# A change to a kernel

A Trainium2 kernel in Tile for eight cores. Each change is traced through the code before it is run; then its result is given, and at the end why.

## The inputs

From the reference program:

~~~python
kernel_name = 'mk_adj_preln_d2_adj_512_a450c2'
def setup_float32(seed: int = 0):
    np.random.seed(seed)
    _w = jnp.asarray
    def _rec_inputs():
        import jax
        import jax.numpy as jnp
        _gk = jax.random.key(0)
        x = -0.0002928 + 1 * jax.random.normal(jax.random.fold_in(_gk, 1), (128, 128, 512), jnp.float32)
        _a = jax.random.bernoulli(jax.random.fold_in(_gk, 2), 0.03125, (128, 128, 128))
        _a = jnp.logical_or(_a, jnp.swapaxes(_a, -1, -2))
        _a = jnp.logical_or(_a, jnp.eye(128, dtype=bool))
        _af = _a.astype(jnp.float32)
        _af = _af * jax.random.uniform(jax.random.fold_in(_gk, 3), (128, 128, 128), jnp.float32, 0.05, 1)
        adj = _af
        _nm = jnp.ones((128, 128), dtype=bool)
        nodemask = jnp.where(_nm, 1.0, 0.0).astype(jnp.float32)
        return x, adj, nodemask
    x, adj, nodemask = _rec_inputs()
    def _L0_gnn_setup():
        import jax, jax.numpy as jnp
        import numpy as np
        B, N, DIN, DOUT, K = (4, 2048, 512, 512, 3)
        key = jax.random.key(0)
        ks = jax.random.split(key, 8)
        X = jax.random.normal(ks[0], (B, N, DIN), dtype=jnp.float32)
        A = jax.random.uniform(ks[1], (B, N, N), dtype=jnp.float32)
        Wv = jax.random.normal(ks[2], (DIN, DOUT), dtype=jnp.float32) * 0.02
        bv = jax.random.normal(ks[3], (DOUT,), dtype=jnp.float32) * 0.02
        aw = jax.random.normal(ks[4], (2 * DOUT, 1), dtype=jnp.float32) * 0.05
        ab = jax.random.normal(ks[5], (1,), dtype=jnp.float32) * 0.05
        Wk = jax.random.normal(ks[6], (K, DIN, DOUT), dtype=jnp.float32) * 0.02
        bk = jax.random.normal(ks[7], (K, DOUT), dtype=jnp.float32) * 0.02
        return {'X': X, 'A': A, 'Wv': Wv, 'bv': bv, 'aw': aw, 'ab': ab, 'Wk': Wk, 'bk': bk}
    _L0_gnn_all = _L0_gnn_setup()
    _L0_gnn_in = {k: v for k, v in _L0_gnn_all.items() if k in ('Wv', 'bv', 'aw', 'ab', 'Wk', 'bk', )}
    del _L0_gnn_all
    def _L1_gnn_setup():
        import jax, jax.numpy as jnp
        import numpy as np
        B, N, IN_DIM, ATT_DIM = (2, 8192, 512, 512)
        key = jax.random.key(0)
        k1, k2, k3, k4 = jax.random.split(key, 4)
        X = jax.random.normal(k1, (B, N, IN_DIM), dtype=jnp.float32)
        adj = jax.random.uniform(k2, (B, N, N), dtype=jnp.float32)
        mask = jnp.ones((B, N), dtype=jnp.float32)
        Wqk = jax.random.normal(k3, (IN_DIM, 2 * ATT_DIM), dtype=jnp.float32) / np.sqrt(IN_DIM)
        Wv = jax.random.normal(k4, (IN_DIM, IN_DIM), dtype=jnp.float32) / np.sqrt(IN_DIM)
        return {'X': X, 'adj': adj, 'mask': mask, 'Wqk': Wqk, 'Wv': Wv}
    _L1_gnn_all = _L1_gnn_setup()
    _L1_gnn_in = {k: v for k, v in _L1_gnn_all.items() if k in ('Wqk', 'Wv', )}
    del _L1_gnn_all
    return {
        "x": x,
        "adj": adj,
        "nodemask": nodemask,
        "L0_gnn_Wv": _L0_gnn_in["Wv"],
        "L0_gnn_bv": _L0_gnn_in["bv"],
        "L0_gnn_aw": _L0_gnn_in["aw"],
        "L0_gnn_ab": _L0_gnn_in["ab"],
        "L0_gnn_Wk": _L0_gnn_in["Wk"],
        "L0_gnn_bk": _L0_gnn_in["bk"],
        "L1_gnn_Wqk": _L1_gnn_in["Wqk"],
        "L1_gnn_Wv": _L1_gnn_in["Wv"],
    }
def setup_inputs():
    return {k: jnp.asarray(v).astype(jnp.bfloat16) for k, v in setup_float32(0).items()}
~~~

## The kernel

This version passes the check below.

~~~python
from contextlib import ExitStack
from concourse import bass, mybir
from concourse.libnrt import ArmIdentity, PhysicalAddress, get_dma_mask_from_physical
from concourse.masks import make_identity
BF = mybir.dt.bfloat16
F32 = mybir.dt.float32
ALU = mybir.AluOpType
ACT = mybir.ActivationFunctionType
AX = mybir.AxisListType
ET = mybir.EngineType
NB = 16
D = 512
KC = D // 128
LN_EPS = 1e-5
INV_SCALE = 1.0 / (512.0 ** 0.5)
GN = 2
GROUPS = [(2 * i, 2) for i in range(7)] + [(14, 1), (15, 1)]
WAVES = [(2 * i, 2) for i in range(6)] + [(b, 1) for b in range(12, 16)]
DRAM_WAVES = 2
def input_shard_spec():
    c = ("core_a", "core_b", "hbm")
    return {
        "x": (c, None, None),
        "adj": (c, None, None),
        "nodemask": (c, None),
    }
def _phys_by_logical():
    phys = {}
    for k in range(512):
        a = ArmIdentity(k, n=512)
        phys[(a.node_id_4, a.logical)] = a.pa.phys
    return phys
class St:
    pass
def kernel(tc, ins, outs):
    nc = tc.nc
    x_d, adj_d, mask_d = ins["x"], ins["adj"], ins["nodemask"]
    out_d = outs[0]
    NG = len(GROUPS)
    with ExitStack() as es:
        def pool(name, bufs, **kw):
            return es.enter_context(tc.tile_pool(name=name, bufs=bufs, **kw))
        const = pool("const", 1)
        work = pool("work", 2)
        accp = pool("acc", 4, space=bass.MemoryType.PSUM)
        trp = pool("trp", 2, space=bass.MemoryType.PSUM)
        smp = pool("smp", 2, space=bass.MemoryType.PSUM)
        dpool = pool("dland", 1, space=bass.MemoryType.DRAM)
        recv = [const.tile([128, 7, n, D], BF, name=f"recv{i}") if i >= DRAM_WAVES else
                dpool.tile([7, n, 128, D], BF, name=f"recv{i}") for i, (s, n) in enumerate(WAVES)]
        Mt = const.tile([128, KC, 8, 64], BF, name="Mt")
        cc = es.enter_context(tc.collective(
            replica_groups=[list(range(8))], shared_outs=[r[:] for r in recv] + [Mt[:]], sems=len(WAVES) + 1))
        xt = const.tile([128, NB, D], BF, name="xt")
        adj = const.tile([128, NB, 128], BF, name="adj")
        adjm = const.tile([128, NB, 128], BF, name="adjm")
        maskr = const.tile([GN, NG, 128], BF, name="maskr")
        wk = [const.tile([128, KC, D], BF, name=f"wk{i}") for i in range(3)]
        wv0 = const.tile([128, KC, D], BF, name="wv0")
        wq = const.tile([128, KC, D], BF, name="wq")
        wks = const.tile([64, D], BF, name="wks")
        wv1 = const.tile([128, KC, D], BF, name="wv1")
        rows = const.tile([12, 128], BF, name="rows")
        bk = const.tile([128, 3, D], BF, name="bk")
        abt = const.tile([128, 1], BF, name="abt")
        wview = lambda w: w.rearrange("(k p) c -> p k c", p=128)
        bview = lambda t, a, b: t[a:b, :, :].rearrange("b i d -> i b d")
        sp, aq = nc.sync, nc.scalar
        sp.dma_start(out=xt[:, 0, :], in_=x_d[0, :, :])
        sp.dma_start(out=xt[:, 1, :], in_=x_d[1, :, :])
        aq.dma_start(out=rows[0:8, :], in_=ins["L0_gnn_aw"][:, :].rearrange("(r c) o -> r (c o)", c=128))
        sp.dma_start(out=wv0[:], in_=wview(ins["L0_gnn_Wv"][:, :]))
        aq.dma_start(out=rows[8:12, :], in_=ins["L0_gnn_bv"][:].rearrange("(r c) -> r c", c=128))
        sp.dma_start(out=wk[2][:], in_=wview(ins["L0_gnn_Wk"][2, :, :]))
        aq.dma_start(out=abt[:], in_=ins["L0_gnn_ab"][:].partition_broadcast(128))
        sp.dma_start(out=adj[:, 0:4, :], in_=bview(adj_d, 0, 4))
        sp.dma_start(out=wq[:], in_=wview(ins["L1_gnn_Wqk"][:, 0:D]))
        spid = nc.sync.partition_id()
        sp.dma_start(out=wks[:], in_=ins["L1_gnn_Wqk"][bass.ds(spid * 64, 64), D:2 * D])
        sp.dma_start(out=xt[:, 2:4, :], in_=bview(x_d, 2, 4))
        sp.dma_start(out=wk[1][:], in_=wview(ins["L0_gnn_Wk"][1, :, :]))
        sp.dma_start(out=wk[0][:], in_=wview(ins["L0_gnn_Wk"][0, :, :]))
        sp.dma_start(out=bk[:], in_=ins["L0_gnn_bk"][:, :].partition_broadcast(128))
        sp.dma_start(out=xt[:, 4:6, :], in_=bview(x_d, 4, 6))
        sp.dma_start(out=adjm[:], in_=mask_d[:, :].partition_broadcast(128))
        sp.dma_start(out=wv1[:], in_=wview(ins["L1_gnn_Wv"][:, :]))
        sp.dma_start(out=xt[:, 6:10, :], in_=bview(x_d, 6, 10))
        sp.dma_start(out=adj[:, 4:, :], in_=bview(adj_d, 4, NB))
        sp.dma_start(out=xt[:, 10:NB, :], in_=bview(x_d, 10, NB))
        for g, (s, n) in enumerate(GROUPS):
            sp.dma_start(out=maskr[0:n, g, :], in_=mask_d[s:s + n, :])
        ident = const.tile([128, 128], BF, name="ident")
        make_identity(nc, ident[:])
        mhalf = const.tile([128, 4], F32, name="mhalf")
        nc.gpsimd.memset(mhalf[:], -0.5)
        identf = const.tile([128, 128], F32, name="identf")
        awbv = const.tile([128, 12], BF, name="awbv")
        u = const.tile([128, KC, 2], BF, name="u")
        c0 = const.tile([128, 2], F32, name="c0")
        bsum = const.tile([128, D], F32, name="bsum")
        bs = lambda b: slice(b * 128, (b + 1) * 128)
        def transpose_w(wt, dst):
            for half in range(2):
                p = trp.tile([128, 2, KC, 128], BF, name="tr")
                for ci in range(2):
                    cch = half * 2 + ci
                    for k in range(KC):
                        nc.tensor.transpose(p[:, ci, k, :], wt[:, k, cch * 128:(cch + 1) * 128], ident[:])
                (nc.scalar.copy if half == 0 else nc.vector.tensor_copy)(
                    dst[:, half * 2:half * 2 + 2, :], p[:].rearrange("p a k c -> p a (k c)"))
        def prep_u1():
            pt = trp.tile([128, 1024], BF, name="tr")
            nc.tensor.transpose(pt[:, 0:12], rows[:, :], ident[0:12, 0:12])
            nc.vector.tensor_copy(awbv[:], pt[:, 0:12])
            wvT = work.tile([128, KC, D], BF, name="wT", bufs=1)
            transpose_w(wv0, wvT)
            return wvT
        def prep_u2(wvT):
            bvb = work.tile([128, KC, 128], BF, name="bvb", bufs=1)
            nc.vector.tensor_copy(bvb[:], awbv[:, 8:12].unsqueeze(2).to_broadcast([128, KC, 128]))
            awr = awbv[:, 0:8].rearrange("p (t k) -> p k t", t=2)
            pu = smp.tile([128, D], F32, name="sm")
            for k in range(KC):
                for c in range(KC):
                    nc.tensor.matmul(pu[:, 2 * k:2 * k + 2], lhsT=wvT[:, c, k * 128:(k + 1) * 128], rhs=awr[:, c, :],
                                     start=(c == 0), stop=(c == KC - 1))
            nc.vector.tensor_copy(u[:].rearrange("p k t -> p (k t)"), pu[:, 0:8])
            pc = smp.tile([128, D], F32, name="sm")
            for t in range(2):
                for c in range(KC):
                    nc.tensor.matmul(pc[:, 0:1], lhsT=bvb[:, c, :], rhs=awbv[:, t * 4 + c:t * 4 + c + 1],
                                     start=(t == 0 and c == 0), stop=(t == 1 and c == KC - 1))
            nc.vector.tensor_tensor(c0[:, 0:1], pc[:, 0:1], abt[:], ALU.add)
            nc.vector.tensor_scalar(c0[:, 1:2], c0[:, 0:1], 0.2, None, ALU.mult)
        def prep_M1():
            wqT = work.tile([128, KC, D], BF, name="wT", bufs=1)
            transpose_w(wq, wqT)
            p = trp.tile([128, KC, 64], BF, name="tr")
            for k in range(KC):
                nc.tensor.transpose(p[:, k, :], wks[:, k * 128:(k + 1) * 128], ident[0:64, 0:64])
            wkT = work.tile([128, KC, 64], BF, name="wksT", bufs=1)
            nc.scalar.copy(wkT[:], p[:])
            return wqT, wkT
        def prep_M2(wqT, wkT):
            p = accp.tile([128, KC, 64], F32, name="acc")
            for k in range(KC):
                for a in range(KC):
                    nc.tensor.matmul(p[:, k, :], lhsT=wqT[:, a, k * 128:(k + 1) * 128], rhs=wkT[:, a, :],
                                     start=(a == 0), stop=(a == KC - 1))
            mine = work.tile([128, KC, 64], BF, name="mine", bufs=1)
            nc.scalar.copy(mine[:], p[:])
            sem = cc.sems[len(WAVES)]
            inc = cc.remote_dma_broadcast_einops(Mt[:], mine[:], remote_sem=sem, repeat="R p k c -> S p k R c")
            cc.wait_inc(sem, inc, acquire=[Mt[:]])
        G = [St() for _ in range(NG)]
        for g, (s, n) in enumerate(GROUPS):
            G[g].s, G[g].n = s, n
            G[g].x = [xt[:, s + b, :] for b in range(n)]
            G[g].x1, G[g].t, G[g].xb, G[g].y, G[g].z = [], [], [], [], []
        def ln_stats(q, b, xin, name):
            if b == 0:
                q.mv = work.tile([128, GN, 2], F32, name=name + "mv")
            st = work.tile([128, 6], F32, name=name + "st", bufs=4)
            nc.vector.bn_stats(st[:], xin)
            nc.vector.bn_aggr(q.mv[:, b, :], st[:])
        def ln_rstd(q, name):
            n = q.n
            q.rstd = work.tile([128, GN], F32, name=name + "rs")
            nc.vector.tensor_scalar(q.rstd[:, 0:n], q.mv[:, 0:n, 1], LN_EPS, None, ALU.add)
            nc.gpsimd.tensor_tensor(q.rstd[:, 0:n], q.rstd[:, 0:n], mhalf[:, 0:n], ALU.pow)
        def ln_norm(q, xin, name):
            hs = []
            for b in range(q.n):
                h = work.tile([128, D], BF, name=name + "h", bufs=4)
                nc.vector.tensor_scalar(h[:], xin[b], q.mv[:, b, 0:1], q.rstd[:, b:b + 1], ALU.subtract, ALU.mult)
                hs.append(h)
            return hs
        def tr(hs, name):
            hT = work.tile([128, KC, GN * 128], BF, name=name + "hT")
            for b in range(len(hs)):
                p = trp.tile([128, KC, 128], BF, name="tr")
                for k in range(KC):
                    nc.tensor.transpose(p[:, k, :], hs[b][:, k * 128:(k + 1) * 128], ident[:])
                nc.scalar.activation(hT[:, :, bs(b)], p[:], ACT.Relu)
            return hT
        def l0_ln1(g):
            q = G[g]
            for b in range(q.n):
                ln_stats(q, b, q.x[b], "a")
            ln_rstd(q, "a")
        def l0_ln2(g):
            G[g].h = ln_norm(G[g], G[g].x, "a")
        def l0_tr(g):
            q = G[g]
            q.hT = []
            for b in range(q.n):
                hT = work.tile([128, KC, 128], BF, name="ahT", bufs=4)
                p = trp.tile([128, KC, 128], BF, name="tr")
                for k in range(KC):
                    nc.tensor.transpose(p[:, k, :], q.h[b][:, k * 128:(k + 1) * 128], ident[:])
                nc.scalar.activation(hT[:], p[:], ACT.Relu)
                q.hT.append(hT)
        def l0_xb(g):
            q = G[g]
            for b in range(q.n):
                xb = work.tile([128, D], F32, name="xb", bufs=4)
                nc.gpsimd.tensor_tensor(xb[:], q.x[b], bsum[:], ALU.add)
                q.xb.append(xb)
        def l0_s(g):
            q = G[g]
            n = q.n
            ps = smp.tile([128, D], F32, name="sm")
            for b in range(n):
                for k in range(KC):
                    nc.tensor.matmul(ps[:, 2 * b:2 * b + 2], lhsT=q.hT[b][:, k, :], rhs=u[:, k, :],
                                     start=(k == 0), stop=(k == KC - 1))
            q.ps = ps
        def l0_s2(g):
            q = G[g]
            n = q.n
            pv = q.ps[:, 0:2 * n].rearrange("p (b t) -> p b t", t=2)
            q.sj = work.tile([128, GN], BF, name="sj")
            nc.vector.tensor_copy(q.sj[:, 0:n], pv[:, :, 0])
            q.si = work.tile([128, 2, GN], F32, name="si")
            nc.vector.tensor_scalar(q.si[:, 0, 0:n], pv[:, :, 1], c0[:, 0:1], None, ALU.add)
            nc.vector.tensor_scalar(q.si[:, 1, 0:n], q.si[:, 0, 0:n], 0.2, None, ALU.mult)
        def l0_pre(g):
            q = G[g]
            n = q.n
            pre = smp.tile([128, 4, 128], F32, name="sm")
            for b in range(n):
                nc.tensor.matmul(pre[:, b, :], lhsT=q.sj[:, b:b + 1].to_broadcast([128, 128]), rhs=ident[:],
                                 start=True, stop=True)
            q.ez = work.tile([128, GN, 128], BF, name="ez")
            q.ez2 = work.tile([128, GN, 128], BF, name="ez2")
            for b in range(n):
                nc.scalar.activation(q.ez[:, b, :], pre[:, b, :], ACT.Exp, bias=q.si[:, 0, b:b + 1])
                nc.scalar.activation(q.ez2[:, b, :], pre[:, b, :], ACT.Exp, bias=q.si[:, 1, b:b + 1], scale=0.2)
        def l0_T(g):
            q = G[g]
            n = q.n
            ez, ez2 = q.ez, q.ez2
            al = work.tile([128, GN, 128], BF, name="al")
            nc.vector.tensor_tensor(ez[:, 0:n, :], ez[:, 0:n, :], ez2[:, 0:n, :], ALU.max)
            rs = work.tile([128, GN], F32, name="rs")
            for b in range(n):
                nc.vector.tensor_tensor_reduce(al[:, b, :], ez[:, b, :], adj[:, q.s + b, :], 1.0, 1e-12,
                                               ALU.mult, ALU.add, rs[:, b:b + 1])
            nc.vector.reciprocal(rs[:, 0:n], rs[:, 0:n])
            q.T = work.tile([128, GN, 128], BF, name="T")
            for b in range(n):
                nc.vector.tensor_scalar(q.T[:, b, :], al[:, b, :], rs[:, b:b + 1], None, ALU.mult)
        def l0_TT(g):
            q = G[g]
            ptt = trp.tile([128, KC, 128], BF, name="tr")
            for b in range(q.n):
                nc.tensor.transpose(ptt[:, b, :], q.T[:, b, :], ident[:])
            q.TT = work.tile([128, GN, 128], BF, name="TT")
            nc.scalar.copy(q.TT[:, 0:q.n, :], ptt[:, 0:q.n, :])
        def l0_Y(g, b):
            q = G[g]
            p = accp.tile([128, D], F32, name="acc")
            for k in range(KC):
                nc.tensor.matmul(p[:], lhsT=q.hT[b][:, k, :], rhs=wk[2][:, k, :], start=(k == 0), stop=(k == KC - 1))
            y = work.tile([128, D], BF, name="y", bufs=4)
            nc.scalar.copy(y[:], p[:])
            q.y.append(y)
        def l0_Z(g, b):
            q = G[g]
            p = accp.tile([128, D], F32, name="acc")
            for k in range(KC):
                nc.tensor.matmul(p[:], lhsT=q.hT[b][:, k, :], rhs=wk[1][:, k, :], start=(k == 0), stop=False)
            nc.tensor.matmul(p[:], lhsT=q.TT[:, b, :], rhs=q.y[b][:], start=False, stop=True)
            z = work.tile([128, D], BF, name="z", bufs=4)
            nc.scalar.copy(z[:], p[:])
            q.z.append(z)
        def l0_H(g, b):
            q = G[g]
            p = accp.tile([128, D], F32, name="acc")
            for k in range(KC):
                nc.tensor.matmul(p[:], lhsT=q.hT[b][:, k, :], rhs=wk[0][:, k, :], start=(k == 0), stop=False)
            nc.tensor.matmul(p[:], lhsT=q.TT[:, b, :], rhs=q.z[b][:], start=False, stop=True)
            t = work.tile([128, D], BF, name="t", bufs=3)
            nc.vector.tensor_tensor(t[:], p[:], q.xb[b][:], ALU.add)
            q.t.append(t)
        def l0_x1(g, b):
            q = G[g]
            x1 = work.tile([128, D], BF, name="x1", bufs=6)
            nc.vector.tensor_tensor(x1[:], q.t[b][:], q.x[b], ALU.max)
            q.x1.append(x1)
            ln_stats(q, b, x1[:], "b")
            if b == q.n - 1:
                ln_rstd(q, "b")
        def l1_norm(g):
            G[g].h2 = ln_norm(G[g], [t[:] for t in G[g].x1], "b")
        def l1_tr(g):
            G[g].h2T = tr(G[g].h2, "b")
        def l1_G(g, half):
            q = G[g]
            w = q.n * 128
            if half == 0:
                q.GT = work.tile([128, KC, GN * 128], BF, name="GT")
            p = accp.tile([128, 2, w], F32, name="acc")
            e0 = half * 2
            for e in range(2):
                for k in range(KC):
                    nc.tensor.matmul(p[:, e, :], lhsT=Mt[:, k, 2 * (e0 + e):2 * (e0 + e) + 2, :].rearrange("p r c -> p (r c)"),
                                     rhs=q.h2T[:, k, 0:w], start=(k == 0), stop=(k == KC - 1))
            nc.scalar.copy(q.GT[:, e0:e0 + 2, 0:w], p[:])
        def l1_S(g):
            q = G[g]
            n = q.n
            pS = smp.tile([128, 4, 128], F32, name="sm")
            for b in range(n):
                for e in range(KC):
                    nc.tensor.matmul(pS[:, b, :], lhsT=q.GT[:, e, bs(b)], rhs=q.h2T[:, e, bs(b)],
                                     start=(e == 0), stop=(e == KC - 1))
            sm = work.tile([128, GN, 128], BF, name="sm_")
            q.w = work.tile([128, GN], F32, name="w")
            for b in range(n):
                nc.vector.tensor_tensor_reduce(sm[:, b, :], pS[:, b, :], adjm[:, q.s + b, :], 1.0, 0.0,
                                               ALU.mult, ALU.add, q.w[:, b:b + 1])
        def l1_pw(g):
            q = G[g]
            n = q.n
            pw = smp.tile([128, D], F32, name="sm")
            nc.tensor.transpose(pw[0:n, 0:128], q.w[:, 0:n], identf[:])
            wr = work.tile([GN, 128], F32, name="wr")
            nc.vector.scalar_tensor_tensor(wr[0:n, :], pw[0:n, 0:128], INV_SCALE, maskr[0:n, g, :], ALU.mult, ALU.mult)
            mx = work.tile([GN, 4], F32, name="mx")
            nc.vector.tensor_reduce(mx[0:n, 0:1], wr[0:n, :], AX.X, ALU.max, negate=True)
            er = work.tile([GN, 128], F32, name="er")
            nc.scalar.activation(er[0:n, :], wr[0:n, :], ACT.Exp, bias=mx[0:n, 0:1], accum_out=mx[0:n, 1:2])
            q.er, q.mx = er, mx
        def l1_sf(g):
            q = G[g]
            n = q.n
            nc.vector.reciprocal(q.mx[0:n, 2:3], q.mx[0:n, 1:2])
            nc.vector.tensor_scalar(q.er[0:n, :], q.er[0:n, :], q.mx[0:n, 2:3], None, ALU.mult)
        def l1_pp(g):
            q = G[g]
            n = q.n
            pp = smp.tile([128, D], F32, name="sm")
            nc.tensor.transpose(pp[:, 0:n], q.er[0:n, :], identf[0:n, 0:n])
            q.p = work.tile([128, GN], F32, name="p")
            nc.vector.tensor_copy(q.p[:, 0:n], pp[:, 0:n])
        def l1_v(g, b):
            q = G[g]
            p = accp.tile([128, D], F32, name="acc")
            for k in range(KC):
                nc.tensor.matmul(p[:], lhsT=q.h2T[:, k, bs(b)], rhs=wv1[:, k, :], start=(k == 0), stop=(k == KC - 1))
            return p
        def l1_out(g, b, p):
            q = G[g]
            nc.vector.scalar_tensor_tensor(q.x[b], p[:], q.p[:, b:b + 1], q.x1[b][:], ALU.mult, ALU.add)
        def sends(g):
            lo, hi = G[g].s, G[g].s + G[g].n
            for wv, (s0, n) in enumerate(WAVES):
                if lo < s0 + n <= hi:
                    send(wv)
        phys_of = _phys_by_logical()
        out_v = out_d[:, :, :].rearrange("(r b) i d -> i r b d", r=8)
        out_f = out_d[:, :, :].rearrange("(r b) i d -> r (b i d)", r=8)
        def send(wv):
            s0, n = WAVES[wv]
            sem = cc.sems[wv]
            sv = xt[:, s0:s0 + n, :]
            for arm in tc.SwitchCoreId([ET.Pool, ET.SP]):
                rank = arm.logical % 8
                if rank == 0:
                    inc = 0
                    for r in range(1, 8):
                        inc += bin(get_dma_mask_from_physical(phys_of[(arm.node_id_4, arm.logical + r)], arm.pa.phys)).count("1")
                    nc.sync.dma_start(out=out_v[:, 0, s0:s0 + n, :], in_=sv)
                    cc.wait_inc(sem, inc, acquire=[recv[wv][:]])
                    if wv < DRAM_WAVES:
                        nc.sync.dma_start(out=out_f[1:8, s0 * 128 * D:(s0 + n) * 128 * D],
                                          in_=recv[wv][:].rearrange("r b i d -> r (b i d)"))
                    else:
                        for b in range(n):
                            nc.sync.dma_start(out=out_v[:, 1:8, s0 + b, :], in_=recv[wv][:, :, b, :])
                else:
                    tgt = phys_of[(arm.node_id_4, arm.logical - rank)]
                    pa = PhysicalAddress.from_phys(tgt, node_id=arm.node_id_4)
                    dst = (recv[wv][rank - 1, :, :, :].rearrange("b i d -> i b d") if wv < DRAM_WAVES
                           else recv[wv][:, rank - 1, :, :])
                    cc.remote_dma(dst, sv, remote_sem=sem, pid=pa.pnc, routing_id=pa.rid,
                                  dma_engine_mask=get_dma_mask_from_physical(arm.pa.phys, tgt))
        def prep_pool():
            nc.gpsimd.tensor_tensor(bsum[:], bk[:, 0, :], bk[:, 1, :], ALU.add)
            nc.gpsimd.tensor_tensor(bsum[:], bsum[:], bk[:, 2, :], ALU.add)
        def prep_adjm(g):
            q = G[g]
            sl = slice(q.s, q.s + q.n)
            nc.gpsimd.tensor_tensor(adjm[:, sl, :], adj[:, sl, :], adjm[:, sl, :], ALU.mult)
        with tc.manual_schedule(engines={ET.PE, ET.DVE, ET.Activation, ET.Pool}):
            def step(g, p, nxs, y=True):
                if y:
                    l0_Y(g, 0)
                    l0_TT(g)
                    l0_Y(g, 1)
                l1_tr(p)
                for nx in nxs:
                    l0_ln1(nx)
                l0_Z(g, 0)
                l1_G(p, 0)
                for nx in nxs:
                    l0_ln2(nx)
                l1_G(p, 1)
                l0_Z(g, 1)
                l1_S(p)
                for nx in nxs:
                    l0_tr(nx)
                l0_H(g, 0)
                l1_pw(p)
                for nx in nxs:
                    l0_s(nx)
                l0_x1(g, 0)
                l1_sf(p)
                for nx in nxs:
                    l0_s2(nx)
                l0_H(g, 1)
                l0_x1(g, 1)
                for nx in nxs:
                    l0_pre(nx)
                v0 = l1_v(p, 0)
                v1 = l1_v(p, 1)
                l1_pp(p)
                for nx in nxs:
                    l0_T(nx)
                l1_norm(g)
                l1_out(p, 0, v0)
                l1_out(p, 1, v1)
                for nx in nxs:
                    l0_xb(nx)
                    prep_adjm(nx)
                sends(p)
            l0_ln1(0)
            l0_ln2(0)
            wvT = prep_u1()
            nc.gpsimd.tensor_copy(identf[:], ident[:])
            l0_tr(0)
            l0_Y(0, 0)
            prep_u2(wvT)
            l0_s(0)
            l0_s2(0)
            l0_Y(0, 1)
            l0_pre(0)
            l0_ln1(1)
            l0_T(0)
            l0_ln2(1)
            mt = prep_M1()
            l0_tr(1)
            prep_M2(*mt)
            l0_s(1)
            l0_s2(1)
            l0_Y(1, 0)
            l0_Y(1, 1)
            l0_TT(0)
            prep_pool()
            l0_xb(0)
            l0_Z(0, 0)
            l0_pre(1)
            l0_Z(0, 1)
            l0_T(1)
            l0_H(0, 0)
            l0_x1(0, 0)
            l0_TT(1)
            l0_H(0, 1)
            l0_x1(0, 1)
            l0_ln1(2)
            l1_norm(0)
            l0_ln2(2)
            prep_adjm(0)
            l0_xb(1)
            prep_adjm(1)
            l0_Z(1, 0)
            l0_Z(1, 1)
            l0_tr(2)
            l0_s(2)
            l0_s2(2)
            l1_tr(0)
            l0_H(1, 0)
            l0_x1(1, 0)
            l1_G(0, 0)
            l0_pre(2)
            l1_G(0, 1)
            l0_H(1, 1)
            l0_T(2)
            l1_S(0)
            l0_x1(1, 1)
            v0 = l1_v(0, 0)
            l1_pw(0)
            v1 = l1_v(0, 1)
            l1_sf(0)
            l1_norm(1)
            l0_xb(2)
            prep_adjm(2)
            l0_Y(2, 0)
            l1_pp(0)
            l1_out(0, 0, v0)
            l1_out(0, 1, v1)
            sends(0)
            l0_TT(2)
            l0_Y(2, 1)
            step(2, 1, [3], y=False)
            step(3, 2, [4])
            step(4, 3, [5])
            step(5, 4, [6])
            step(6, 5, [7, 8])
            A, B, p = 7, 8, 6
            l0_Y(A, 0)
            l0_TT(A)
            l0_Y(B, 0)
            l0_TT(B)
            l0_Z(A, 0)
            l1_tr(p)
            l0_H(A, 0)
            l0_x1(A, 0)
            l1_norm(A)
            l0_Z(B, 0)
            l1_G(p, 0)
            l1_G(p, 1)
            l0_H(B, 0)
            l1_S(p)
            l0_x1(B, 0)
            l1_tr(A)
            v0 = l1_v(p, 0)
            l1_pw(p)
            l1_G(A, 0)
            l1_G(A, 1)
            l1_norm(B)
            l1_sf(p)
            v1 = l1_v(p, 1)
            l1_pp(p)
            l1_out(p, 0, v0)
            l1_out(p, 1, v1)
            sends(p)
            l1_tr(B)
            l1_S(A)
            l1_G(B, 0)
            l1_pw(A)
            l1_G(B, 1)
            l1_sf(A)
            va = l1_v(A, 0)
            l1_S(B)
            l1_pp(A)
            l1_out(A, 0, va)
            sends(A)
            l1_pw(B)
            vb = l1_v(B, 0)
            l1_sf(B)
            l1_pp(B)
            l1_out(B, 0, vb)
            sends(B)
~~~

## The check

Each version is built for the chip and then run in the instruction-level simulator with its race detector on. The run must end, and the outputs must be finite and agree with the reference within bounds. A version can fail by a data race, a semaphore race, a deadlock, NaN or inf, wrong values, a read of memory that it has not written, or a refusal by the build. The simulator fills memory that was never written with NaN and refuses most reads of bytes that still belong to an earlier tile. Tile gives a tile its slot at its first write; tiles of one tag take their slots in the order in which the code first writes them, while other ready work may be reordered; a deadlock over slots is found when the kernel is built. The race detector takes semaphore waits and drains, with what follows from them, as order. Queue order serves between TensorE's matmuls and transposes, except in the row-tile case below; on another engine it does not order a compute instruction's write after an earlier compute instruction's read, whatever the distance. It also counts as data races, when nothing orders them, two engines on one PSUM bank and 32-partition quadrant, reads included; two matmuls from different row tiles of one tiling mode into one bank and quadrant; and two Pool instructions in which different Q7 cores both read or both write the same 16 partitions, the cores being counted from each operand's start partition. A wait on an engine's compute instruction covers its earlier compute instructions. Most reads of SBUF or PSUM bytes last written under another tensor's name are refused, padding included.

## Change 1, to the kernel above

~~~diff
--- before.py
+++ after.py
@@ -67,25 +67,25 @@
         bview = lambda t, a, b: t[a:b, :, :].rearrange("b i d -> i b d")
         sp, aq = nc.sync, nc.scalar
         sp.dma_start(out=xt[:, 0, :], in_=x_d[0, :, :])
+        aq.dma_start(out=rows[0:8, :], in_=ins["L0_gnn_aw"][:, :].rearrange("(r c) o -> r (c o)", c=128))
         sp.dma_start(out=xt[:, 1, :], in_=x_d[1, :, :])
-        aq.dma_start(out=rows[0:8, :], in_=ins["L0_gnn_aw"][:, :].rearrange("(r c) o -> r (c o)", c=128))
+        aq.dma_start(out=rows[8:12, :], in_=ins["L0_gnn_bv"][:].rearrange("(r c) -> r c", c=128))
         sp.dma_start(out=wv0[:], in_=wview(ins["L0_gnn_Wv"][:, :]))
-        aq.dma_start(out=rows[8:12, :], in_=ins["L0_gnn_bv"][:].rearrange("(r c) -> r c", c=128))
         sp.dma_start(out=wk[2][:], in_=wview(ins["L0_gnn_Wk"][2, :, :]))
         aq.dma_start(out=abt[:], in_=ins["L0_gnn_ab"][:].partition_broadcast(128))
-        sp.dma_start(out=adj[:, 0:4, :], in_=bview(adj_d, 0, 4))
+        sp.dma_start(out=xt[:, 2:4, :], in_=bview(x_d, 2, 4))
         sp.dma_start(out=wq[:], in_=wview(ins["L1_gnn_Wqk"][:, 0:D]))
         spid = nc.sync.partition_id()
         sp.dma_start(out=wks[:], in_=ins["L1_gnn_Wqk"][bass.ds(spid * 64, 64), D:2 * D])
-        sp.dma_start(out=xt[:, 2:4, :], in_=bview(x_d, 2, 4))
+        sp.dma_start(out=adj[:, 0:4, :], in_=bview(adj_d, 0, 4))
         sp.dma_start(out=wk[1][:], in_=wview(ins["L0_gnn_Wk"][1, :, :]))
         sp.dma_start(out=wk[0][:], in_=wview(ins["L0_gnn_Wk"][0, :, :]))
+        sp.dma_start(out=xt[:, 4:6, :], in_=bview(x_d, 4, 6))
         sp.dma_start(out=bk[:], in_=ins["L0_gnn_bk"][:, :].partition_broadcast(128))
-        sp.dma_start(out=xt[:, 4:6, :], in_=bview(x_d, 4, 6))
         sp.dma_start(out=adjm[:], in_=mask_d[:, :].partition_broadcast(128))
+        sp.dma_start(out=adj[:, 4:, :], in_=bview(adj_d, 4, NB))
         sp.dma_start(out=wv1[:], in_=wview(ins["L1_gnn_Wv"][:, :]))
         sp.dma_start(out=xt[:, 6:10, :], in_=bview(x_d, 6, 10))
-        sp.dma_start(out=adj[:, 4:, :], in_=bview(adj_d, 4, NB))
         sp.dma_start(out=xt[:, 10:NB, :], in_=bview(x_d, 10, NB))
         for g, (s, n) in enumerate(GROUPS):
             sp.dma_start(out=maskr[0:n, g, :], in_=mask_d[s:s + n, :])
@@ -99,22 +99,21 @@
         c0 = const.tile([128, 2], F32, name="c0")
         bsum = const.tile([128, D], F32, name="bsum")
         bs = lambda b: slice(b * 128, (b + 1) * 128)
-        def transpose_w(wt, dst):
-            for half in range(2):
-                p = trp.tile([128, 2, KC, 128], BF, name="tr")
-                for ci in range(2):
-                    cch = half * 2 + ci
-                    for k in range(KC):
-                        nc.tensor.transpose(p[:, ci, k, :], wt[:, k, cch * 128:(cch + 1) * 128], ident[:])
-                (nc.scalar.copy if half == 0 else nc.vector.tensor_copy)(
-                    dst[:, half * 2:half * 2 + 2, :], p[:].rearrange("p a k c -> p a (k c)"))
-        def prep_u1():
-            pt = trp.tile([128, 1024], BF, name="tr")
+        def transpose_w(wt, dst, half, evac):
+            p = accp.tile([128, 2, KC, 128], BF, name="acc")
+            for ci in range(2):
+                cch = half * 2 + ci
+                for k in range(KC):
+                    nc.tensor.transpose(p[:, ci, k, :], wt[:, k, cch * 128:(cch + 1) * 128], ident[:])
+            evac(dst[:, half * 2:half * 2 + 2, :], p[:].rearrange("p a k c -> p a (k c)"))
+        def prep_rows():
+            pt = smp.tile([128, 1024], BF, name="sm")
             nc.tensor.transpose(pt[:, 0:12], rows[:, :], ident[0:12, 0:12])
             nc.vector.tensor_copy(awbv[:], pt[:, 0:12])
-            wvT = work.tile([128, KC, D], BF, name="wT", bufs=1)
-            transpose_w(wv0, wvT)
-            return wvT
+        def warm(n):
+            p = accp.tile([128, D], F32, name="acc")
+            for i in range(n):
+                nc.tensor.matmul(p[:, 0:128], lhsT=ident[:], rhs=ident[:], start=True, stop=True)
         def prep_u2(wvT):
             bvb = work.tile([128, KC, 128], BF, name="bvb", bufs=1)
             nc.vector.tensor_copy(bvb[:], awbv[:, 8:12].unsqueeze(2).to_broadcast([128, KC, 128]))
@@ -132,15 +131,13 @@
                                      start=(t == 0 and c == 0), stop=(t == 1 and c == KC - 1))
             nc.vector.tensor_tensor(c0[:, 0:1], pc[:, 0:1], abt[:], ALU.add)
             nc.vector.tensor_scalar(c0[:, 1:2], c0[:, 0:1], 0.2, None, ALU.mult)
-        def prep_M1():
-            wqT = work.tile([128, KC, D], BF, name="wT", bufs=1)
-            transpose_w(wq, wqT)
+        def prep_wks():
             p = trp.tile([128, KC, 64], BF, name="tr")
             for k in range(KC):
                 nc.tensor.transpose(p[:, k, :], wks[:, k * 128:(k + 1) * 128], ident[0:64, 0:64])
             wkT = work.tile([128, KC, 64], BF, name="wksT", bufs=1)
             nc.scalar.copy(wkT[:], p[:])
-            return wqT, wkT
+            return wkT
         def prep_M2(wqT, wkT):
             p = accp.tile([128, KC, 64], F32, name="acc")
             for k in range(KC):
@@ -280,6 +277,10 @@
             for k in range(KC):
                 nc.tensor.matmul(p[:], lhsT=q.hT[b][:, k, :], rhs=wk[0][:, k, :], start=(k == 0), stop=False)
             nc.tensor.matmul(p[:], lhsT=q.TT[:, b, :], rhs=q.z[b][:], start=False, stop=True)
+            q.hp = p
+        def l0_t(g, b):
+            q = G[g]
+            p = q.hp
             t = work.tile([128, D], BF, name="t", bufs=3)
             nc.vector.tensor_tensor(t[:], p[:], q.xb[b][:], ALU.add)
             q.t.append(t)
@@ -407,102 +408,114 @@
                 for nx in nxs:
                     l0_ln2(nx)
                 l1_G(p, 1)
+                for nx in nxs:
+                    l0_tr(nx)
                 l0_Z(g, 1)
+                for nx in nxs:
+                    l0_s(nx)
+                    l0_s2(nx)
                 l1_S(p)
-                for nx in nxs:
-                    l0_tr(nx)
                 l0_H(g, 0)
                 l1_pw(p)
-                for nx in nxs:
-                    l0_s(nx)
+                l0_t(g, 0)
+                for nx in nxs:
+                    l0_pre(nx)
                 l0_x1(g, 0)
                 l1_sf(p)
-                for nx in nxs:
-                    l0_s2(nx)
                 l0_H(g, 1)
+                l0_t(g, 1)
                 l0_x1(g, 1)
-                for nx in nxs:
-                    l0_pre(nx)
                 v0 = l1_v(p, 0)
-                v1 = l1_v(p, 1)
-                l1_pp(p)
                 for nx in nxs:
                     l0_T(nx)
                 l1_norm(g)
+                l1_pp(p)
+                v1 = l1_v(p, 1)
                 l1_out(p, 0, v0)
                 l1_out(p, 1, v1)
                 for nx in nxs:
                     l0_xb(nx)
                     prep_adjm(nx)
                 sends(p)
+            warm(28)
             l0_ln1(0)
             l0_ln2(0)
-            wvT = prep_u1()
+            prep_rows()
             nc.gpsimd.tensor_copy(identf[:], ident[:])
+            wvT = work.tile([128, KC, D], BF, name="wT", bufs=1)
+            transpose_w(wv0, wvT, 0, nc.vector.tensor_copy)
             l0_tr(0)
+            transpose_w(wv0, wvT, 1, nc.vector.tensor_copy)
             l0_Y(0, 0)
             prep_u2(wvT)
+            l0_Y(0, 1)
             l0_s(0)
             l0_s2(0)
-            l0_Y(0, 1)
+            wqT = work.tile([128, KC, D], BF, name="wT", bufs=1)
+            transpose_w(wq, wqT, 0, nc.scalar.copy)
             l0_pre(0)
             l0_ln1(1)
+            transpose_w(wq, wqT, 1, nc.vector.tensor_copy)
+            wkT = prep_wks()
+            l0_ln2(1)
             l0_T(0)
-            l0_ln2(1)
-            mt = prep_M1()
             l0_tr(1)
-            prep_M2(*mt)
+            prep_M2(wqT, wkT)
+            l0_Y(1, 0)
             l0_s(1)
             l0_s2(1)
-            l0_Y(1, 0)
             l0_Y(1, 1)
+            l0_pre(1)
             l0_TT(0)
             prep_pool()
             l0_xb(0)
             l0_Z(0, 0)
-            l0_pre(1)
+            l0_T(1)
             l0_Z(0, 1)
-            l0_T(1)
+            l0_ln1(2)
+            l0_TT(1)
             l0_H(0, 0)
+            l0_t(0, 0)
             l0_x1(0, 0)
-            l0_TT(1)
             l0_H(0, 1)
+            l0_t(0, 1)
             l0_x1(0, 1)
-            l0_ln1(2)
+            l0_ln2(2)
+            l0_Z(1, 0)
             l1_norm(0)
-            l0_ln2(2)
+            l0_xb(1)
             prep_adjm(0)
-            l0_xb(1)
             prep_adjm(1)
-            l0_Z(1, 0)
+            l0_tr(2)
             l0_Z(1, 1)
-            l0_tr(2)
             l0_s(2)
             l0_s2(2)
+            l0_H(1, 0)
+            l0_t(1, 0)
+            l0_x1(1, 0)
             l1_tr(0)
-            l0_H(1, 0)
-            l0_x1(1, 0)
+            l0_pre(2)
+            l0_H(1, 1)
+            l0_t(1, 1)
+            l0_x1(1, 1)
+            l0_T(2)
+            l1_norm(1)
             l1_G(0, 0)
-            l0_pre(2)
             l1_G(0, 1)
-            l0_H(1, 1)
-            l0_T(2)
+            l0_Y(2, 0)
             l1_S(0)
-            l0_x1(1, 1)
+            l0_TT(2)
+            l0_Y(2, 1)
+            l1_pw(0)
+            l1_sf(0)
             v0 = l1_v(0, 0)
-            l1_pw(0)
-            v1 = l1_v(0, 1)
-            l1_sf(0)
-            l1_norm(1)
             l0_xb(2)
             prep_adjm(2)
-            l0_Y(2, 0)
+            v1 = l1_v(0, 1)
             l1_pp(0)
             l1_out(0, 0, v0)
             l1_out(0, 1, v1)
             sends(0)
-            l0_TT(2)
-            l0_Y(2, 1)
             step(2, 1, [3], y=False)
             step(3, 2, [4])
             step(4, 3, [5])
@@ -513,42 +526,44 @@
             l0_TT(A)
             l0_Y(B, 0)
             l0_TT(B)
+            l1_tr(p)
             l0_Z(A, 0)
-            l1_tr(p)
-            l0_H(A, 0)
-            l0_x1(A, 0)
-            l1_norm(A)
-            l0_Z(B, 0)
             l1_G(p, 0)
             l1_G(p, 1)
+            l0_H(A, 0)
+            l0_t(A, 0)
+            l1_S(p)
+            l0_x1(A, 0)
+            l0_Z(B, 0)
+            l1_pw(p)
+            l1_norm(A)
+            v0 = l1_v(p, 0)
+            l1_sf(p)
             l0_H(B, 0)
-            l1_S(p)
+            l0_t(B, 0)
             l0_x1(B, 0)
+            l1_pp(p)
+            l1_out(p, 0, v0)
+            l1_norm(B)
             l1_tr(A)
-            v0 = l1_v(p, 0)
-            l1_pw(p)
+            v1 = l1_v(p, 1)
+            l1_out(p, 1, v1)
+            sends(p)
             l1_G(A, 0)
             l1_G(A, 1)
-            l1_norm(B)
-            l1_sf(p)
-            v1 = l1_v(p, 1)
-            l1_pp(p)
-            l1_out(p, 0, v0)
-            l1_out(p, 1, v1)
-            sends(p)
             l1_tr(B)
             l1_S(A)
             l1_G(B, 0)
             l1_pw(A)
+            l1_sf(A)
             l1_G(B, 1)
-            l1_sf(A)
             va = l1_v(A, 0)
             l1_S(B)
             l1_pp(A)
             l1_out(A, 0, va)
             sends(A)
+            vb = l1_v(B, 0)
             l1_pw(B)
-            vb = l1_v(B, 0)
             l1_sf(B)
             l1_pp(B)
             l1_out(B, 0, vb)
~~~

### Trace

1. The hunks, in order.
 - DMA list: the `aq` loads of `rows` move up; `xt[:, 2:4]` and `adj[:, 0:4]` swap; `xt[:, 4:6]` and `adj[:, 4:]` go earlier. Slices are unchanged.
 - `transpose_w` does one half per call, in tag "acc" (accp, 4 slots) instead of "tr", with a chosen evacuator. `prep_u1` becomes `prep_rows`, in tag "sm" (smp, 2 slots). `warm` is new and uses "acc".
 - `prep_M1` becomes `prep_wks`; the `wT` tiles (bufs=1) are made in the schedule.
 - `l0_H` splits; `q.hp` carries its PSUM tile to `l0_t`.
 - `step`, the preamble and the tail are reordered.

2. DMA hunk. Does a moved load overlap another or lose a reader's wait? The `xt` slices are 0, 1, 2:4, 4:6, 6:10 and 10:16; `adj` is 0:4 and 4:16; `rows` is 0:8 and 8:12. All are disjoint, and each set covers its tile. Every load still precedes its compute readers in the code, so Tile records the RAW dependencies. The `adjm` mask load precedes `prep_adjm`, which rewrites it in place. Nothing depended on the SP order.

3. Shapes and banks. `p = accp.tile([128, 2, KC, 128], BF, name="acc")` is 2·4·128·2 = 2048 bytes, one bank, the same as an F32 `[128, D]`. `pt` in "sm" is 1024·2 = 2048 bytes. The pools stay at 4+2+2 = 8 banks, which is the whole PSUM. All eight 128-column transposes are written before the evacuation reads the full tile, and `prep_rows` reads only the 0:12 it wrote. The Trainium skill's PSUM page lets a transpose write the input dtype, and bf16 reads by ScalarE and VectorE are legal. The unit-step even runs here avoid the page's pairing trouble. The 12 rows of `rows` are written by both `aq` loads.

4. `warm(28)`. Could it read unwritten memory or hold a slot? It reads only `ident`, written by `make_identity` earlier, and writes `p[:, 0:128]` with `start=True, stop=True` 28 times. Nobody reads the tile; its release depends on its accessors, all TensorE. Rewriting the same columns is in PE order from the same full-row mode. Its slot is next needed after wv halves 0 and 1 and `l0_Y(0, 0)`, by `l0_Y(0, 1)`, and that write is also PE. Stale bits in a reused bank are cleared by each group's first `start=True`.

5. The "wT" single slot. `wvT` is first written by the DVE evacuation of half 0 and last read by `pu` matmuls in `prep_u2`. `wqT` is first written by `transpose_w(wq, wqT, 0, nc.scalar.copy)`. Is that after `prep_u2` in code? Yes: `prep_u2`, `l0_Y(0, 1)`, `l0_s(0)`, `l0_s2(0)`, then the wq half. The ACT copy waits for PE work that needs nothing later on ACT. `wqT` halves and `wkT` are complete before `prep_M2(wqT, wkT)`, so the slot order has no cycle.

6. "acc" with held tiles. Since four engines run in code order, a cycle needs a tile that finds all four slots held by tiles still read later in the code. In `step`, `l0_H(g, 0)` is held over `l1_pw` to `l0_t(g, 0)`, with no acc tile between. `l0_H(g, 1)` is followed at once by its `l0_t`. `v0` and `v1` make two held tiles until `l1_out`. In the tail `v0` is held across `l0_H(B, 0)`: two. `v1` comes after `l1_out(p, 0, v0)`. In the preamble `v0`, `v1` have no acc allocation between except each other. The maximum is two of four.

7. "sm" and "tr". `ps` is held from `l0_s` to `l0_s2`, and every pair is now adjacent, for nx 7 and 8 as well: s(7), s2(7), s(8), s2(8). `pre`, `pS`, `pw`, `pp`, `pu`, `pc` and `pt` end inside their own functions. "tr" tiles do too. Two slots hold.

8. "ahT", 4 slots, is the tightest: `l0_tr(nx)` now precedes `l0_Z(g, 1)`, while `q.hT[b]` of g lives until `l0_H(g, b)`.
 - Preamble: tr(0) takes two, tr(1) two; tr(2) needs the group 0 slots, whose last readers `l0_H(0, 0)` and `l0_H(0, 1)` precede it.
 - Step(2,1,[3]): tr(3) needs group 1, finished by `l0_H(1, 1)` in the preamble.
 - Step(4,3,[5]): 2 for g=4 plus 2 for 5.
 - Step(6,5,[7, 8]): 2 for g=6 plus one each for 7 and 8, four.
 No slot is awaited from a later instruction.

9. Other two-slot tags.
 - "TT": TT(0) and TT(1) both live before `l0_H(0, 0)`; TT(2) comes after `l0_H(1, 1)`.
 - "T": T(1) follows TT(0), T(2) follows TT(1); T(7) and T(8) follow TT(6).
 - "ez", "sj" and "si": at nx 7, 8 two are written, then both are used before any third.
 - "amv" and "ars": ln1(7), ln1(8), then both ln2.
 - "bmv" and "brs": norm(A) precedes x1(B)'s successors, and only A and B could be open.
 - "bhT": in the tail `l1_tr(A)` joins p, and `l1_tr(B)` comes after `l1_v(p, 1)`. Two suffice.
 - "GT": G(B) half 0 follows `l1_S(A)`.

10. The larger tags. "x1" holds p and g, or p, A and B: four of six. "bh" holds at most two groups. "xb": xb(1) follows `l0_t(0, 1)`, xb(2) follows `l0_t(1, 1)`, and xb(7), xb(8) follow `l0_t(6, 1)`. "y" takes Y(0) and Y(1), four, and Y(2, 0) comes after `l0_Z(1, 1)`. "t" lives from `l0_t` to `l0_x1`.

11. Does a moved read precede its writer? `l0_s(0)` follows `prep_u2` (`u`, `c0`). `l0_Z(1, 0)` follows `l0_TT(1)`, which follows `l0_T(1)` and `l0_pre(1)`. `l0_t(0, 0)` follows `l0_xb(0)` and `prep_pool`; `l0_t(1, 0)` follows `l0_xb(1)`. `l1_tr(0)` follows `l1_norm(0)`, after `l0_x1(0, 1)`. `l1_S(0)` follows `prep_adjm(0)`, and adjm(2) precedes step(3, 2). Each `l0_x1` follows its `l0_t`, so `q.t[b]` exists. In the tail `l1_out(p, 0, v0)` follows `l1_pp(p)`, and `sends(p)` follows both outs.

12. `q.hp` is read before the next `l0_H` of the same group in every place: preamble, step and tail. A and B are distinct groups. Could a wrong PSUM tile reach `t`? No call order allows it.

13. Cross-engine and cross-core. Each acc bank is evacuated by DVE or ACT and reused by PE; the release gives the next writer its wait. Pool operations keep start partition 0, so the cores match their own partitions. The sends keep their wave order, and nonzero ranks do not wait for a result of rank 0 in them. The Mt broadcast still precedes `l1_G(0, 0)`, and no core's part of it needs another core's result.

14. Weighing. The riskiest new access is `l0_tr(nx)` claiming "ahT" slots earlier; it closes because the previous group's `l0_H(g, 1)` precedes it, leaving exactly four live. The transposes in "acc" close through the 2048-byte count and full writes. No fault is found; the forecast is a pass.

Verdict before the run: it passes the check (chance of passing: 91 in 100).

### Result

The version passed the check.

## Why change 1 passed

A near version deadlocked:

~~~text
concourse.bass_interp.DeadlockException: Deadlock detected!
Tile sm_5062 (needed by I-5063, InstMatmult from kernel.py::317) is waiting for a slot of tag 'sm' (without tag= or offset=, a tile's tag is its name) of pool 'smp' (bufs=2); all of that tag's slots are held by sm_5052, sm_5057.
If the tiles on a line above must be live at the same time, raise bufs= for their tag or give some of them another tag.
Core 0, ins I-5064, InstMatmult from kernel.py::317 deadlocked waiting for instruction I-5063, InstMatmult from kernel.py::317 to start in instruction I-5064
[cut]
~~~

From that version to this one:

~~~diff
--- before.py
+++ after.py
@@ -414,7 +414,6 @@
                 for nx in nxs:
                     l0_s(nx)
+                    l0_s2(nx)
                 l1_S(p)
-                for nx in nxs:
-                    l0_s2(nx)
                 l0_H(g, 0)
                 l1_pw(p)
~~~

The place that decides is `smp`, with two slots for tag "sm". Each `l0_s` leaves its `ps` tile held until `l0_s2` reads it, and `step(6, 5, [7, 8])` runs the loop for two groups. This version calls `l0_s2(nx)` directly after `l0_s(nx)`, so one `ps` can be released before the next is needed, and `l1_S(p)` finds a slot.

The near version put `l0_s2` in a second loop after `l1_S(p)`. Groups 7 and 8 then hold both slots when `l1_S` needs `pS`. Under `manual_schedule` PE and DVE keep code order: PE's first `pS` matmul waits for a slot, the DVE reduce in `l1_S` waits for `pS`, and `l0_s2`, which would free the slots, stands behind that reduce.

The message states the rule and the holders. From `sm_5052` to `sm_5057` to `sm_5062` is five ids each, which fits one tile and four matmuls of a one-block group. The message does not name the function, but it gives the line: counted on from the hunk of change 1 that ends at line 286, line 317 is `nc.tensor.matmul(pS[:, b, :], ...` in `l1_S`, and the two versions differ only from line 414 on. I-5063 is therefore the first matmul of `l1_S`.

The starting kernel also ran all `l0_s` before all `l0_s2`, but only `l0_x1` and `l1_sf` stood between, and neither takes an "sm" tile. With one `nx`, one `ps` plus `pS` fits.

The trace in hindsight. The forecast was right. Step 7 decided it: it counted two "sm" slots and listed s(7), s2(7), s(8), s2(8) as adjacent, which is exactly the order the near version lacks. No step that the verdict rests on is false. Step 13 only overstates: "Each acc bank is evacuated by DVE or ACT" does not hold for the tile of `warm`, which nothing reads, as step 4 had said. Step 14 chose the "ahT" slots as the riskiest access; its four live tiles recount correctly, but the near run shows that "sm" was the place one line from a deadlock. The pass settles for the checker the "acc", "wT", "TT" and "bhT" counts; no chip run of this version is shown.

To carry over. When a hand-ordered change moves a PSUM producer away from its evacuation, count the tiles of that tag held at each new allocation, at the call with the longest group list (here `[7, 8]`), against `bufs`.
